# A change to a kernel

A Trainium2 kernel in Tile. Each change is traced through the code before it is run; then its result is given, and at the end why.

## The inputs

From the reference program:

~~~python
kernel_name = 'mk_sandwich_d1_jaxref_r4_4a7449'
_drawn_inputs = setup_inputs
def setup_inputs(seed: int=0):
    np.random.seed(seed)
    _w = jnp.asarray
    def _L0_attn_setup():
        import jax, jax.numpy as jnp
        import numpy as np
        import math
        HIDDEN = 512
        NUM_HEADS = 16
        HEAD_SIZE = HIDDEN // NUM_HEADS
        BATCH = 2
        SEQ = 512
        key = jax.random.key(seed)
        k_x, k_wq, k_bq, k_wo, k_bo = jax.random.split(key, 5)
        scale_in = 1.0 / math.sqrt(HIDDEN)
        return {'x': jax.random.normal(k_x, (BATCH, SEQ, HIDDEN), dtype=jnp.float32), 'Wqkv': jax.random.normal(k_wq, (HIDDEN, 3 * HIDDEN), dtype=jnp.float32) * scale_in, 'bqkv': jax.random.normal(k_bq, (3 * HIDDEN,), dtype=jnp.float32) * 0.01, 'Wo': jax.random.normal(k_wo, (HIDDEN, HIDDEN), dtype=jnp.float32) * scale_in, 'bo': jax.random.normal(k_bo, (HIDDEN,), dtype=jnp.float32) * 0.01}
    _L0_attn_in = _L0_attn_setup()
    def _L0_ffn_setup():
        import jax, jax.numpy as jnp
        import numpy as np
        ZERO_POINT = 128.0
        def _dequant(wq, scale):
            return (wq.astype(jnp.float32) - ZERO_POINT) * scale[:, None]
        key = jax.random.key(seed)
        ks = jax.random.split(key, 7)
        H, I = (512, 2048)
        B, S = (2, 512)
        hidden_state = jax.random.normal(ks[0], (B, S, H), dtype=jnp.float32)
        gate_w = jax.random.randint(ks[1], (I, H), 0, 64, dtype=jnp.int32)
        up_w = jax.random.randint(ks[2], (I, H), 0, 64, dtype=jnp.int32)
        down_w = jax.random.randint(ks[3], (H, I), 0, 64, dtype=jnp.int32)
        gate_scale = jax.random.uniform(ks[4], (I,), dtype=jnp.float32) * 0.02
        up_scale = jax.random.uniform(ks[5], (I,), dtype=jnp.float32) * 0.02
        down_scale = jax.random.uniform(ks[6], (H,), dtype=jnp.float32) * 0.02
        return {'hidden_state': hidden_state, 'gate_w': gate_w, 'gate_scale': gate_scale, 'up_w': up_w, 'up_scale': up_scale, 'down_w': down_w, 'down_scale': down_scale}
    _L0_ffn_in = _L0_ffn_setup()
    _d = {'L0_attn_x': _L0_attn_in['x'], 'L0_attn_Wqkv': _L0_attn_in['Wqkv'], 'L0_attn_bqkv': _L0_attn_in['bqkv'], 'L0_attn_Wo': _L0_attn_in['Wo'], 'L0_attn_bo': _L0_attn_in['bo'], 'L0_ffn_gate_w': _L0_ffn_in['gate_w'], 'L0_ffn_gate_scale': _L0_ffn_in['gate_scale'], 'L0_ffn_up_w': _L0_ffn_in['up_w'], 'L0_ffn_up_scale': _L0_ffn_in['up_scale'], 'L0_ffn_down_w': _L0_ffn_in['down_w'], 'L0_ffn_down_scale': _L0_ffn_in['down_scale']}
    _x0 = _d['L0_attn_x']
    _d['L0_attn_x'] = jax.random.normal(jax.random.fold_in(jax.random.key(seed), 1), (4, 1024, 512), dtype=_x0.dtype)
    del _x0
    return _d
def setup_inputs(seed=0):
    import zlib
    import numpy as np
    out = dict(_drawn_inputs(seed))
    spreads = {}
    factors = {}
    for name, (base, spread) in spreads.items():
        noise = np.random.default_rng([zlib.crc32(name.encode()), seed]).standard_normal(out[name].shape)
        drawn = base * np.exp(spread * noise) if base else spread * noise
        out[name] = jnp.asarray(drawn.astype(out[name].dtype))
    for name, factor in factors.items():
        out[name] = (out[name] * factor).astype(out[name].dtype)
    return out
~~~

## The kernel

This version passes the check below.

~~~python
import math
from contextlib import ExitStack
import concourse.bass as bass
import concourse.tile as tile
from concourse import mybir
from concourse.bass import ts
from concourse.masks import make_identity
from concourse._compat import with_exitstack
F32 = mybir.dt.float32
F32R = mybir.dt.float32r
BF16 = mybir.dt.bfloat16
I32 = mybir.dt.int32
AF = mybir.ActivationFunctionType
ALU = mybir.AluOpType
AX = mybir.AxisListType
P = 128
MASKED = -10000.0
ZERO_POINT = 128.0
EPS = 1e-5
EXACT = 4096.0 - ZERO_POINT
@with_exitstack
def tile_attn_ffn_sandwich(
    ctx: ExitStack,
    tc: tile.TileContext,
    x: bass.AP,
    wqkv: bass.AP,
    bqkv: bass.AP,
    wo: bass.AP,
    bo: bass.AP,
    gate_wt: bass.AP,
    gate_s: bass.AP,
    up_wt: bass.AP,
    up_s: bass.AP,
    down_wt: bass.AP,
    down_s: bass.AP,
    out: bass.AP,
):
    nc = tc.nc
    B, S, H = x.shape
    I = gate_wt.shape[1]
    HC = H // P
    D = 32
    HPB = P // D
    NJ = S // P
    NT = B * NJ
    IC = I // P
    GT = 4
    RSQ = 1.0 / math.sqrt(D)
    IB = 256
    pre = {}
    keep = ctx.enter_context(tc.tile_pool(name="keep", bufs=1))
    dram = ctx.enter_context(
        tc.tile_pool(name="between", bufs=1, space=bass.MemoryType.DRAM)
    )
    x2 = dram.tile([B, S, H], F32, tag="x2", name="x2")
    x3 = dram.tile([B, S, H], F32, tag="x3", name="x3")
    ident = keep.tile([P, P], F32, tag="ident", name="ident")
    make_identity(nc, ident)
    minus_half = keep.tile([P, 1], F32, tag="minus_half", name="minus_half")
    nc.gpsimd.memset(minus_half, -0.5)
    def mean_rstd(pool, tiles, name):
        n = len(tiles)
        mv = pool.tile([P, n, 2], F32, tag="mv", name=f"mv_{name}")
        for i, t in enumerate(tiles):
            st = pool.tile([P, 6], F32, tag="st", name=f"st_{name}_{i}")
            nc.vector.bn_stats(st, t)
            nc.vector.bn_aggr(mv[:, i, :], st)
        rs = pool.tile([P, n], F32, tag="rs", name=f"rs_{name}")
        nc.gpsimd.tensor_scalar_add(rs, mv[:, :, 1], EPS)
        nc.gpsimd.tensor_tensor(
            mv[:, :, 1], rs, minus_half.to_broadcast((P, n)), ALU.pow
        )
        return mv
    def normalized(dst, src, mv, i):
        nc.vector.tensor_scalar(
            dst, src, mv[:, i, 0:1], mv[:, i, 1:2], ALU.subtract, ALU.mult
        )
    def turned_load(dst, src):
        for k in range(4):
            nc.sync.dma_start(
                dst[k * 32 : (k + 1) * 32].rearrange("i c (a r) -> i c a r", r=32),
                src.rearrange("(a i) (c k r) -> k i c a r", i=32, k=4, r=32)[k],
            )
    def weight_blocks(k):
        return (
            gate_wt.rearrange("(c p) i -> p c i", p=P)[:, :, ts(k, IB)],
            up_wt.rearrange("(c p) i -> p c i", p=P)[:, :, ts(k, IB)],
            down_wt.rearrange("(k p) h -> p k h", p=P)[:, ts(k, IB // P), :],
        )
    with ExitStack() as actx:
        pctx = actx.enter_context(ExitStack())
        wproj = pctx.enter_context(tc.tile_pool(name="a_proj", bufs=1))
        pxn = pctx.enter_context(tc.tile_pool(name="a_xn", bufs=3))
        def right(name, bufs):
            return actx.enter_context(tc.tile_pool(name=name, bufs=bufs, side="right"))
        e1, e2, e3, p4 = right("a_e1", 1), right("a_e2", 2), right("a_e3", 3), right("a_4", 4)
        cpool = right("a_w", 1)
        p1, p2, p3 = right("a_1", 1), right("a_2", 2), right("a_3", 3)
        ppt = right("a_pt", 3)
        ps_st = actx.enter_context(
            tc.tile_pool(name="a_st", bufs=1, space=bass.MemoryType.PSUM)
        )
        ps_big = actx.enter_context(
            tc.tile_pool(name="a_big", bufs=2, space=bass.MemoryType.PSUM)
        )
        ps_acc = actx.enter_context(
            tc.tile_pool(name="a_acc", bufs=1, space=bass.MemoryType.PSUM)
        )
        ps_own = actx.enter_context(
            tc.tile_pool(name="a_own", bufs=1, space=bass.MemoryType.PSUM)
        )
        wsrc = wqkv.rearrange("(c p) n -> p c n", p=P)
        w_in = {}
        def load_w(hb, parts):
            for which in parts:
                t = wproj.tile([P, HC, P], F32, tag=f"w{which}{hb}", name=f"w{which}{hb}")
                o = which * H + hb * P
                nc.scalar.dma_start(t, wsrc[:, :, o : o + P])
                w_in[which, hb] = t
        wo_sb = cpool.tile([P, HC, H], F32, tag="wo", name="wo_sb")
        b_sb = cpool.tile([P, 3 * HC], F32, tag="b_in", name="b_sb")
        bo_sb = e1.tile([P, H], F32, tag="bo", name="bo_sb")
        nc.scalar.dma_start(b_sb, bqkv)
        load_w(0, range(2))
        rest = [lambda: load_w(0, [2])]
        for hb in range(1, HC):
            rest += [lambda hb=hb, k=k: load_w(hb, [k]) for k in range(3)]
        rest += [
            lambda: nc.scalar.dma_start(wo_sb, wo.rearrange("(c p) n -> p c n", p=P)),
            lambda: nc.scalar.dma_start(bo_sb, bo.to_broadcast((P, H))),
        ]
        bq_sb = cpool.tile([P, HC], F32, tag="bq", name="bq_sb")
        nc.vector.tensor_scalar_mul(bq_sb, b_sb[:, :HC], RSQ)
        ident_bf = cpool.tile([P, P], BF16, tag="ident_bf", name="ident_bf")
        nc.vector.tensor_copy(ident_bf, ident)
        bound = cpool.tile([P, P], F32, tag="bound", name="bound")
        nc.gpsimd.memset(bound, 3.0e38)
        nc.gpsimd.affine_select(
            out=bound, in_=bound, compare_op=ALU.is_ge, fill=MASKED, base=0,
            pattern=[[-1, P]], channel_multiplier=1,
        )
        zero = cpool.tile([P, 1], F32, tag="zero", name="zero")
        nc.gpsimd.memset(zero, 0.0)
        masked = cpool.tile([P, 1], F32, tag="masked", name="masked")
        nc.gpsimd.memset(masked, MASKED)
        ones = cpool.tile([P, D], F32, tag="ones", name="ones")
        nc.gpsimd.memset(ones, 1.0)
        ones_bf = cpool.tile([P, P], BF16, tag="ones_bf", name="ones_bf")
        nc.gpsimd.memset(ones_bf, 1.0)
        sel = cpool.tile([P, P], BF16, tag="sel", name="sel")
        nc.gpsimd.memset(sel, 0.0)
        for h in range(HPB):
            nc.gpsimd.memset(sel[h * D : h * D + 3, h * D : (h + 1) * D], 1.0)
        behind = e1.tile([P, S], F32, tag="behind", name="behind")
        nc.gpsimd.iota(
            behind, pattern=[[-1, S]], base=S - 1, channel_multiplier=0,
            allow_small_or_imprecise_dtypes=True,
        )
        vl = e1.tile([P, S + 1], F32, tag="vl", name="vl")
        nc.gpsimd.memset(vl[:, S : S + 1], 0.0)
        least = [
            cpool.tile([P, 4, HPB], F32, tag=f"least{g}", name=f"least{g}")
            for g in range(S // 512)
        ]
        for g, t in enumerate(least):
            nc.gpsimd.memset(t, -MASKED)
        nc.gpsimd.affine_select(
            out=least[-1], in_=least[-1], compare_op=ALU.is_gt, fill=3.0e38,
            base=4 * P - 1, pattern=[[-P, 4], [0, HPB]], channel_multiplier=-1,
        )
        left = cpool.tile([P, 4, HPB, D], F32, tag="left", name="left")
        nc.gpsimd.memset(left, 0.0)
        upper = left.bitcast(BF16)[:, :, :, 1::2]
        blocks = [
            src[r * P : (r + 1) * P, k * 512 : (k + 1) * 512]
            for src in (gate_wt, up_wt, down_wt)
            for r in range(src.shape[0] // P)
            for k in range(src.shape[1] // 512)
        ]
        fits = keep.tile([1, 1], I32, tag="fits", name="fits")
        greatest = keep.tile([P, len(blocks)], F32, tag="greatest", name="greatest")
        v_turned = dram.tile([B, HC, 2, P, 512], F32, tag="v_turned", name="v_turned")
        actx.enter_context(
            tc.manual_schedule(
                engines={
                    mybir.EngineType.PE, mybir.EngineType.Activation,
                    mybir.EngineType.DVE, mybir.EngineType.Pool, mybir.EngineType.SP,
                }
            )
        )
        G = S // 512
        steps = [(b, hb, g) for b in range(B) for hb in range(HC) for g in range(G)]
        at = {}
        n_periods = 0
        for step in steps:
            at[step] = n_periods
            n_periods += 4 * (step[2] + 1)
        direct = steps[-2:]
        WAIT = 1
        LEAD = 12
        state = {"p": -LEAD}
        begun = []
        def begin(ahead, f):
            begun.append((state["p"] + ahead, f))
        def begin_due():
            for t, f in [w for w in begun if w[0] <= state["p"]]:
                begun.remove((t, f))
                f()
        later = []
        def beside(shape, name, dtype=F32):
            state["banks"] = state.get("banks", 0) + 1
            first = state.get("first", False) and not state.get("last")
            state["first"] = False
            pool, tag = (ps_own, "own") if first else (ps_big, "big")
            return pool.tile(shape, dtype, tag=tag, name=name)
        def by_columns(out, pairs):
            for c, (lhsT, rhs) in enumerate(pairs):
                for k in range(P // D):
                    nc.tensor.matmul(
                        out[k * D : (k + 1) * D, :],
                        lhsT=lhsT[:, k * D : (k + 1) * D],
                        rhs=rhs,
                        start=(c == 0),
                        stop=(c == len(pairs) - 1),
                    )
        def maxima(step, jj, k, halves, alone=False):
            b, hb, g = step
            if ("nm", step) not in state:
                state["nm", step] = e3.tile(
                    [P, 2, 4, HPB], F32, tag="nm", name=f"nm_{b}_{hb}_{g}"
                )
            nm = state["nm", step]
            qT, kT = state["q", b, hb], state["k", b, hb]
            j = 4 * g + jj
            n = min((j + 1) * P - 512 * k, 512)
            for u in halves:
                pool, tag = (ps_st, "st") if alone and u else (ps_big, "big")
                sc = pool.tile(
                    [P, 2, 512], F32, tag=tag,
                    name=f"sc_{b}_{hb}_{j}_{k}_{u}",
                )
                for h in (2 * u, 2 * u + 1):
                    nc.tensor.matmul(
                        sc[:, h % 2, :n],
                        lhsT=qT[h * D : (h + 1) * D, ts(j, P)],
                        rhs=kT[h * D : (h + 1) * D, 512 * k : 512 * k + n],
                        start=True,
                        stop=True,
                    )
                if k == g:
                    nc.vector.tensor_tensor(
                        sc[:, :, n - P : n], sc[:, :, n - P : n],
                        bound.unsqueeze(1).to_broadcast((P, 2, P)), ALU.min,
                    )
                nc.vector.tensor_reduce(
                    nm[:, k, jj, 2 * u : 2 * u + 2], sc[:, :, :n], AX.X, ALU.max, negate=True
                )
        def shift_parts(step):
            g = step[2]
            nm = state["nm", step]
            m = nm[:, 0]
            if g:
                nc.vector.tensor_tensor(m, m, nm[:, 1], ALU.min)
            nc.vector.tensor_tensor(left[:, :, :, 0], m, least[g], ALU.min)
            for k in range(2):
                nc.vector.tensor_tensor(
                    left[:, :, :, k + 1], left[:, :, :, k], upper[:, :, :, k], ALU.subtract
                )
        def shift_rows(step):
            b, hb, g = step
            pm = beside([P, 4, P], f"pm_{b}_{hb}_{g}", BF16)
            for jj in range(4):
                nc.tensor.transpose(
                    pm[:, jj, :], upper[:, jj].rearrange("p h d -> p (h d)"), ident_bf
                )
            mT = p2.tile([P, 512], BF16, tag="mT", name=f"mT_{b}_{hb}_{g}")
            nc.scalar.copy(mT, pm.rearrange("p j n -> p (j n)"))
            state["mT", step] = mT
        def masked_part(step):
            b, hb, g = step
            mT = state["mT", step]
            pb = beside([P, 512], f"pb_{b}_{hb}_{g}")
            nc.tensor.matmul(pb, lhsT=sel, rhs=mT, start=True, stop=True)
            t1 = e2.tile([P, 512], F32, tag="t1", name=f"t1_{b}_{hb}_{g}")
            nc.scalar.activation(t1, pb, AF.Exp, bias=masked)
            t2 = e2.tile([P, 512], F32, tag="t2", name=f"t2_{b}_{hb}_{g}")
            def counts():
                if g == G - 1:
                    nc.gpsimd.memset(t1[:, 511:512], 0.0)
                nc.gpsimd.tensor_tensor(t2, behind[:, ts(g, 512)], t1, ALU.mult)
            def sums():
                nc.gpsimd.tensor_tensor(t1, t1, vl[:, 512 * g + 1 : 512 * g + 513], ALU.mult)
            def shared():
                sums()
                emitted["shared", step] = state["p"]
            later[:0] = (counts, shared)
            state["extra", step] = t1, t2
        def weights(step, c, halves):
            b, hb, g = step
            qT, kT, mT = state["q", b, hb], state["k", b, hb], state["mT", step]
            q0 = max(c * P, 512 * g)
            n = 512 * (g + 1) - q0
            st = {}
            for u in halves:
                pool, tag = (ps_big, "big") if u and len(halves) > 1 else (ps_st, "st")
                st[u] = pool.tile([P, 2, 512], F32, tag=tag, name=f"st_{b}_{hb}_{g}_{c}_{u}")
            heads = [h for u in halves for h in (2 * u, 2 * u + 1)]
            for h in heads:
                nc.tensor.matmul(
                    st[h // 2][:, h % 2, :n],
                    lhsT=ones_bf[h * D : h * D + 3, :],
                    rhs=mT[h * D : h * D + 3, 512 - n :],
                    start=True,
                    stop=False,
                )
            for h in heads:
                nc.tensor.matmul(
                    st[h // 2][:, h % 2, :n],
                    lhsT=kT[h * D : (h + 1) * D, ts(c, P)],
                    rhs=qT[h * D : (h + 1) * D, q0 : q0 + n],
                    start=False,
                    stop=True,
                )
            if ("pT", step, c) not in state:
                to_sum = c == 0
                state["pT", step, c] = (e2 if to_sum else ppt).tile(
                    [P, HPB, 512], F32, tag="sum" if to_sum else "pT", name=f"pT_{b}_{hb}_{g}_{c}"
                )
                if to_sum:
                    state["sum", step] = state["pT", step, c]
            for u in halves:
                pT = state["pT", step, c][:, 2 * u : 2 * u + 2, :]
                nc.scalar.activation(pT[:, :, :n], st[u][:, :, :n], AF.Exp)
                if c >= 4 * g:
                    nc.gpsimd.affine_select(
                        out=pT[:, :, :P], in_=pT[:, :, :P], compare_op=ALU.is_ge, fill=0.0,
                        base=0, pattern=[[0, 2], [1, P]], channel_multiplier=-1,
                    )
        def width(step, c):
            return 512 * (step[2] + 1) - max(c * P, 512 * step[2])
        def values(step, c):
            b, hb, g = step
            v, pT, n = state["vt", b, hb], state["pT", step, c], width(step, c)
            if c == 0:
                state["po"] = ps_acc.tile([P, 512], F32, tag="po", name=f"po_{b}_{hb}_{g}")
            if step in direct:
                if c == 0:
                    state["pd"] = ps_own.tile([P, 512], F32, tag="own", name=f"pd_{b}_{hb}_{g}")
                sums(state["pd"], pT, n, c == 0, c == 4 * g + 3)
            for h in range(HPB):
                nc.tensor.matmul(
                    state["po"][h * D : (h + 1) * D, 512 - n :],
                    lhsT=v[:, c, h * D : (h + 1) * D],
                    rhs=pT[:, h, :n],
                    start=(c == 0),
                    stop=(c == 4 * g + 3),
                )
        def sums(pd, pT, n, start=True, stop=True):
            for h in range(HPB):
                nc.tensor.matmul(
                    pd[h * D : (h + 1) * D, 512 - n :],
                    lhsT=ones,
                    rhs=pT[:, h, :n],
                    start=start,
                    stop=stop,
                )
        def add_up(step, c, wide):
            if c == 0 or c == 4 * step[2] + 3 or step in direct or wide != (c <= 4 * step[2]):
                return
            n = width(step, c)
            for k in range(0, HPB, 2):
                total, pT = (t[:, k : k + 2] for t in (state["sum", step], state["pT", step, c]))
                if wide:
                    nc.gpsimd.dma_start(total, pT, accum_op=ALU.add)
                else:
                    nc.gpsimd.tensor_tensor(
                        total[:, :, 512 - n :], total[:, :, 512 - n :], pT[:, :, :n], ALU.add
                    )
        def finish(step):
            b, hb, g = step
            if g == 0:
                state["o", b, hb] = (p2 if hb < HC - 1 else p1).tile(
                    [P, S], F32, tag=f"o{hb}", name=f"o_{b}_{hb}"
                )
            o = state["o", b, hb]
            t1, t2 = state.pop(("extra", step))
            assert ("shared", step) in emitted
            if step == steps[-1]:
                def quarter(k):
                    q, p, s = t1[:, ts(k, P)], o[:, ts(4 * g + k, P)], t2[:, ts(k, P)]
                    nc.vector.tensor_tensor(s, state["pd"][:, ts(k, P)], s, ALU.add)
                    nc.vector.reciprocal(s, s)
                    nc.vector.tensor_tensor(q, state["po"][:, ts(k, P)], q, ALU.add)
                    nc.vector.tensor_tensor(p, q, s, ALU.mult)
                quarter(0)
                for k in range(1, 4):
                    state["quarter", b, 4 * g + k - 1] = lambda k=k: quarter(k)
                return
            nc.vector.tensor_tensor(t1, state["po"], t1, ALU.add)
            state["quotients", step] = t1, t2
            if step in direct:
                quotients(step)
        def quotients(step):
            b, hb, g = step
            o = state["o", b, hb]
            t1, t2 = state.pop(("quotients", step))
            if step in direct:
                pd = state["pd"]
            else:
                pd = beside([P, 512], f"pd_{b}_{hb}_{g}")
                sums(pd, state.pop(("sum", step)), 512, True, False)
                sums(pd, state["pT", step, 4 * g + 3], P, False, True)
            nc.vector.tensor_tensor(t2, pd, t2, ALU.add)
            def divide(k):
                if k < 4:
                    nc.vector.reciprocal(t2[:, ts(k, P)], t2[:, ts(k, P)])
                if k > 0:
                    q = ts(k - 1, P)
                    nc.gpsimd.tensor_tensor(
                        o[:, ts(4 * g + k - 1, P)], t1[:, q], t2[:, q], ALU.mult
                    )
            for k in range(5):
                later.append(lambda k=k: divide(k))
        def ln_load(b, j):
            xr = e3.tile([P, H], F32, tag="xr", name=f"xr_{b}_{j}")
            nc.sync.dma_start(xr, x[b, j * P : (j + 1) * P, :])
            state["xr", b, j] = xr
        def ln_stats(b, j):
            state["mv", b, j] = mean_rstd(p4, [state["xr", b, j]], f"a{b}_{j}")
        def ln_norm(b, j):
            xn = e2.tile([P, H], F32, tag="xn", name=f"xn_{b}_{j}")
            normalized(xn, state.pop(("xr", b, j)), state.pop(("mv", b, j)), 0)
            state["xn", b, j] = xn
        def ln_turn(b, j):
            half, i = divmod(j, NJ // 2)
            if i == 0:
                state["xnT", b, half] = pxn.tile(
                    [P, HC, S // 2], F32, tag="xnT", name=f"xnT_{b}_{half}"
                )
            xn = state.pop(("xn", b, j))
            pt = beside([P, HC, P], f"xt_{b}_{j}")
            for c in range(HC):
                nc.tensor.transpose(pt[:, c, :], xn[:, ts(c, P)], ident)
            nc.scalar.copy(state["xnT", b, half][:, :, ts(i, P)], pt)
        def project(b, hb, which, q):
            xnT = state["xnT", b, q // 2]
            name = "qkv"[which], b, hb
            if name not in state:
                state[name] = (p3 if which < 2 else p1).tile(
                    [P, S], F32, tag=f"in{which}", name=f"in_{b}_{hb}_{which}"
                )
            pq = beside([P, 256], f"pq_{b}_{hb}_{which}_{q}")
            by_columns(
                pq, [(w_in[which, hb][:, c, :], xnT[:, c, ts(q % 2, 256)]) for c in range(HC)]
            )
            t = state[name][:, ts(q, 256)]
            if which == 0:
                nc.scalar.activation(t, pq, AF.Identity, bias=bq_sb[:, hb : hb + 1], scale=RSQ)
            else:
                bias = b_sb[:, which * HC + hb : which * HC + hb + 1]
                nc.scalar.activation(t, pq, AF.Identity, bias=bias)
        def turn_v(b, hb, half):
            if half == 0:
                state["vt", b, hb] = p2.tile([P, NJ, P], F32, tag="vt", name=f"vt_{b}_{hb}")
            vt = state["vt", b, hb][:, 4 * half : 4 * half + 4, :]
            nc.vector.transpose(
                vt, state["v", b, hb][:, ts(half, 512)].rearrange("p (c n) -> p c n", n=P)
            )
            kept = v_turned[b, hb, half]
            def back():
                for k in range(4):
                    nc.sync.dma_start(
                        vt[k * D : (k + 1) * D].rearrange("i c (h d) -> i c h d", d=D),
                        kept.rearrange("(h i) (c k d) -> k i c h d", i=D, k=4, d=D)[k],
                    )
            begin(1, lambda: nc.sync.dma_start(kept.rearrange("p (c n) -> p c n", n=P), vt))
            begin(2, back)
        def later_v(b, hb):
            nc.vector.tensor_tensor_scan(
                vl[:, S - 1 :: -1], state.pop(("v", b, hb))[:, ::-1],
                zero.to_broadcast((P, S)), 0.0, ALU.add, ALU.add,
            )
        def project_out(b, j, half):
            if half == 0:
                state.pop("keep_rows", lambda: None)()
                xo = e2.tile([P, H], F32, tag="xo", name=f"xo_{b}_{j}")
                nc.sync.dma_start(xo, x[b, j * P : (j + 1) * P, :])
                state["y"] = e2.tile([P, H], F32, tag="y", name=f"y_{b}_{j}"), xo
            y, xo = state["y"]
            py = beside([P, 256], f"py_{b}_{j}_{half}")
            by_columns(
                py, [(state["o", b, c][:, ts(j, P)], wo_sb[:, c, ts(half, 256)]) for c in range(HC)]
            )
            nc.vector.tensor_tensor(y[:, ts(half, 256)], py, bo_sb[:, ts(half, 256)], ALU.add)
            if half == 0 and ("quarter", b, j) in state:
                state.pop(("quarter", b, j))()
            if half == 1:
                if ("ymv", b, j - 1) in state:
                    store_out(b, j - 1)
                state["rows at", b, j] = state["p"]
                state["ymv", b, j] = mean_rstd(p4, [y], f"o{b}_{j}"), y, xo
        def store_out(b, j):
            mv, y, xo = state.pop(("ymv", b, j))
            normalized(y, y, mv, 0)
            nc.gpsimd.tensor_tensor(xo, xo, y, ALU.add)
            def keep_rows():
                if state.pop(("kept", b, j), None):
                    nc.sync.dma_start(x2[b, j * P : (j + 1) * P, :], xo)
            state["kept", b, j] = True
            state["keep_rows"] = keep_rows
            if state["p"] < n_periods - 2:
                begin(1, keep_rows)
            else:
                keep_rows()
        def look_load(n):
            if n < len(blocks):
                state["look", n] = e1.tile([P, 512], I32, tag="look", name=f"look_{n}")
                nc.sync.dma_start(state["look", n], blocks[n])
        def look(n):
            nc.vector.tensor_reduce(
                greatest[:, n : n + 1], state.pop(("look", n)), AX.X, ALU.max,
                apply_absolute_value=True,
            )
            begin(1, lambda: look_load(n + 1))
        def load_raw(k, what, place):
            shape = [P, IB // P, H] if what == "d" else [P, HC, IB]
            t = pre["stage"].tile(shape, I32, tag=f"raw_{place}", name=f"raw_{what}{k}")
            nc.sync.dma_start(t, weight_blocks(k)["gud".index(what)])
            return t
        def ffn_begin():
            pctx.close()
            pool = ctx.enter_context(tc.tile_pool(name="pre", bufs=1))
            tiles = {
                "gs": [P, IC], "us": [P, IC], "ds": [P, H], "rows": [P, GT, H],
                "hi": [P, HC, GT * P], "lo": [P, HC, GT * P],
                "g": [P, HC, IB], "u": [P, HC, IB], "d": [P, IB // P, H],
            }
            for k, shape in tiles.items():
                dtype = F32 if k in ("gs", "us", "ds", "rows") else F32R
                pre[k] = pool.tile(shape, dtype, tag=f"pre_{k}", name=f"pre_{k}")
            pre["stage"] = ctx.enter_context(tc.tile_pool(name="pre_raw", bufs=1))
            for i in range(GT):
                nc.sync.dma_start(pre["rows"][:, i, :], x2[0, i * P : (i + 1) * P, :])
            pre["raw"] = [load_raw(0, "g", 0), load_raw(0, "u", 1)]
            nc.sync.dma_start(pre["gs"], gate_s)
            nc.sync.dma_start(pre["us"], up_s)
            nc.sync.dma_start(pre["ds"], down_s.to_broadcast((P, H)))
        def ffn_stage(i):
            if i < GT:
                state["mv2", i] = mean_rstd(p4, [pre["rows"][:, i, :]], f"f{i}")
            if i > 1:
                xn = state.pop(("xn2", i - 2))
                pt = beside([P, HC, P], f"xt2_{i - 2}")
                for c in range(HC):
                    nc.tensor.transpose(pt[:, c, :], xn[:, ts(c, P)], ident)
                hi, lo = (pre[k][:, :, ts(i - 2, P)] for k in ("hi", "lo"))
                nc.scalar.copy(hi, pt)
                nc.vector.tensor_tensor(lo, pt, hi, ALU.subtract)
            if 0 < i <= GT:
                xn = e2.tile([P, H], F32, tag="xn", name=f"xn2_{i - 1}")
                normalized(xn, pre["rows"][:, i - 1, :], state.pop(("mv2", i - 1)), 0)
                state["xn2", i - 1] = xn
            if i < 3:
                k = "gud"[i]
                nc.vector.tensor_scalar_add(pre[k], pre["raw"].pop(0), -ZERO_POINT)
                pre["raw"].append(load_raw(*((0, "d", 0), (1, "u", 1), (1, "g", 0))[i]))
            if i == 3:
                pre["raw"].reverse()
        def check_weights():
            pf = beside([P, P], "pf")
            most = p4.tile([P, 1], F32, tag="most", name="most")
            nc.vector.tensor_reduce(most, greatest, AX.X, ALU.max)
            nc.tensor.transpose(pf[:1, :], most, ident)
            top = p4.tile([1, 1], F32, tag="top", name="top")
            nc.vector.tensor_reduce(top, pf[:1, :], AX.X, ALU.max)
            nc.vector.tensor_scalar(fits, top, EXACT, None, ALU.is_le)
        FULL = 1.75
        lanes = {k: [] for k in ("qk", "v", "out")}
        whole = {k: [] for k in ("rows", "ln", "turn", "scan")}
        emitted = {}
        def put(lane, cost, due, ready, f, *args):
            lane.append((cost, due, ready, f, args))
        def count(what):
            emitted[what] = emitted.get(what, 0) + 1
        def in_piece(b, hb, which, q):
            project(b, hb, which, q)
            count(("v" if which == 2 else "qk", b, hb))
        def ln_stage(b, j):
            if j < NJ:
                ln_load(b, j)
            if 0 <= j - 1 < NJ:
                ln_stats(b, j - 1)
            if 0 <= j - 2 < NJ:
                ln_norm(b, j - 2)
            if 0 <= j - 3 < NJ:
                ln_turn(b, j - 3)
            count(("ln", b))
        def normed(b, q):
            return emitted.get(("ln", b), 0) >= NJ // 2 * (q // 2 + 1) + 3
        def turn_piece(b, hb, half):
            turn_v(b, hb, half)
            if half:
                free = emitted.get(("shared", steps[steps.index((b, hb, 0)) - 1]), -99) + 2
                put(whole["scan"], 0, at[b, hb, 0] - 1, lambda p: p >= free, later_v, b, hb)
        NQ = S // 256
        for b in range(B):
            here, after = at[b, 0, 0], at[b, 0, 0] + n_periods // B
            for j in range(NJ + 3):
                put(whole["ln"], 0, here - 24,
                    lambda p, b=b, j=j, t=here - 46: p >= t and (
                        j - 3 < NJ // 2 or b == 0 or emitted.get(("v", b - 1, HC - 1), 0) >= 2
                    ),
                    ln_stage, b, j)
            for hb in range(HC):
                i = at[b, hb, 0]
                for q in range(NQ):
                    for which in range(2):
                        put(lanes["qk"], FULL, i - LEAD - 1 + (4 if q >= NQ // 2 else 0),
                            lambda p, b=b, i=i, q=q: p >= i - 24 and normed(b, q),
                            in_piece, b, hb, which, q)
                early = 2 if (b, hb) == (B - 1, HC - 1) else 0
                for q in range(NQ):
                    put(lanes["v"], FULL, i - 5 - 2 * early,
                        lambda p, b=b, i=i - early, q=q: p >= i - 11 and normed(b, q),
                        in_piece, b, hb, 2, q)
                for half in range(2):
                    put(whole["turn"], 0, i - 2,
                        lambda p, b=b, hb=hb, half=half, n=NQ // 2 * (half + 1):
                            emitted.get(("v", b, hb), 0) >= n
                            and (not half or at[b, hb, 0] == 0
                                 or ("shared", steps[steps.index((b, hb, 0)) - 1]) in emitted),
                        turn_piece, b, hb, half)
            for j in range(NJ):
                for half in range(2):
                    due = after + 39
                    put(lanes["out"], FULL, min(due, n_periods - 1 if j < 4 else n_periods + 9),
                        lambda p, t=after - 4 + WAIT if j < 4 else after + 4 + WAIT: p >= t,
                        project_out, b, j, half)
            put(lanes["out"], 0.1, due + 1,
                lambda p, b=b: state.get(("rows at", b, NJ - 1), p) < p, store_out, b, NJ - 1)
        def heads(of, p):
            return sorted(
                (lane[0][1], k) for k, lane in of.items() if lane and lane[0][2](p)
            )
        def piece(lane):
            cost, due, ready, f, args = lane.pop(0)
            f(*args)
            return cost
        spare = [0.0]
        def rate(p):
            may = sorted(w[:2][::-1] for lane in lanes.values() for w in lane if w[2](p))
            got = total = 0.0
            for due, cost in may:
                total += cost
                got = max(got, total / max(due + 1 - p, 1))
            if p < at[1, 0, 0] - 4:
                return got
            left = sum(w[0] for lane in lanes.values() for w in lane if w[1] < n_periods)
            return max(got, left / max(n_periods - p, 1))
        def fill(p, most):
            while most > 0:
                ahead = heads(lanes, p)
                if not ahead:
                    spare[0] = min(spare[0], FULL)
                    return
                due, k = ahead[0]
                if spare[0] < lanes[k][0][0] / 2 and due > p:
                    return
                spare[0] -= piece(lanes[k])
                state["filled"] = p
                most -= 1
        def fill_whole(p):
            ahead = sorted(heads(whole, p), key=lambda h: h[1] not in ("rows", "scan"))
            banks = state.get("banks", 0)
            if ahead:
                piece(whole[ahead[0][1]])
            return state.get("banks", 0) > banks
        while emitted.get(("ln", 0)) != NJ + 3:
            piece(whole["ln"])
            if emitted["ln", 0] >= NJ:
                rest.pop(0)()
            turned = emitted["ln", 0] - 3
            if turned > 0 and turned % 2 == 0:
                for _ in range(2):
                    piece(lanes["qk"])
        assert emitted["qk", 0, 0] == 2 * NQ
        units = []
        for step in steps:
            g = step[2]
            units += [(step, jj, 0) for jj in range(4) if g]
            units += [(step, jj, g) for jj in (3, 2, 1, 0)]
        tiles = [(step, c) for step in steps for c in range(4 * (step[2] + 1))]
        ends = {at[step] + 4 * (step[2] + 1) + WAIT: step for step in steps[:-2]}
        looks = iter(range(len(blocks)))
        look_load(0)
        for p in range(-LEAD, n_periods + 1):
            unit = units[p + LEAD] if p + LEAD < len(units) else None
            now = tiles[p] if 0 <= p < n_periods else None
            before = tiles[p - 1] if p >= 1 else None
            spare[0] = max(spare[0], -FULL / 2) + rate(p)
            if rest:
                rest.pop(0)()
            state["last"] = bool(before) and before[0] in direct
            state["p"] = p
            begin_due()
            if before:
                add_up(*before, wide=True)
            for u in range(2):
                state["first"] = True
                if now and (unit or u == 0):
                    weights(*now, [u] if unit else range(2))
                if unit and now:
                    maxima(*unit, [1 - u])
                elif unit and u == 0:
                    maxima(*unit, range(2), alone=True)
                if before and u == 1:
                    add_up(*before, wide=False)
                if later:
                    later.pop(0)()
                if u == 1 and p in ends:
                    quotients(ends[p])
                if u == 0:
                    narrow = unit and now and now[1] - 4 * now[0][2] > 1
                    if before and not narrow:
                        values(*before)
                        if before[1] == 4 * before[0][2] + 3:
                            finish(before[0])
                    if not fill_whole(p) and (
                        not now or now[1] - 4 * now[0][2] > 1 or spare[0] > 1.5 * FULL
                    ):
                        fill(p, 1)
                if narrow and u == (state.get("filled") == p):
                    values(*before)
                    narrow = False
            if unit and unit[1:] == (0, unit[0][2]):
                shift_parts(unit[0])
                put(whole["rows"], 0, p, lambda q, p=p: q > p + 1, shift_rows, unit[0])
            if now and now[1] == 1:
                put(whole["rows"], 0, p + 1, lambda q, p=p: q > p, masked_part, now[0])
            if p < 0 and state.get("filled") != p:
                spare[0] = max(spare[0], FULL / 2)
            if unit and now and now[1] - 4 * now[0][2] > 1 and state.get("filled") != p:
                spare[0] = max(spare[0], FULL / 2)
            fill(p, 9)
            if p >= 0 and p % 3 == 0:
                n = next(looks, None)
                if n is not None:
                    look(n)
            if p > at[B - 1, HC - 1, 0] - LEAD and not pre and not (lanes["qk"] or lanes["v"]):
                ffn_begin()
                for i in range(GT + 2):
                    put(whole["ln"], 0, n_periods, lambda q, t=p + 3 + i: q >= t, ffn_stage, i)
                put(whole["ln"], 0, n_periods, lambda q: True, check_weights)
        for k in ("rows", "ln", "turn", "scan"):
            assert not whole[k], (k, len(whole[k]))
        while later:
            later.pop(0)()
        assert next(looks, None) is None and pre
        state["p"] = n_periods + 9
        begin_due()
        while lanes["out"]:
            piece(lanes["out"])
        assert not begun
        assert not any(lanes.values()), lanes
    def ffn(exact):
        MM = F32R if exact else F32
        with ExitStack() as fctx:
            fctx.enter_context(
                tc.manual_schedule(
                    engines={
                        mybir.EngineType.PE, mybir.EngineType.Activation,
                        mybir.EngineType.DVE, mybir.EngineType.Pool,
                    }
                )
            )
            def pool(name, bufs, **kw):
                return fctx.enter_context(
                    tc.tile_pool(name=name, bufs=bufs, reuse_waits="tile", **kw)
                )
            wpool = pool("f_w", 1)
            p1 = pool("f_1", 1)
            p3 = pool("f_3", 3)
            p2 = pool("f_2", 2)
            p4 = pool("f_4", 4)
            spool = pool("f_stage", 3)
            e1 = pool("f_e", 1)
            ps_acc = pool("f_acc", 1, space=bass.MemoryType.PSUM)
            ps_gu = pool("f_gu", 4, space=bass.MemoryType.PSUM)
            gs_sb, us_sb, ds_sb = pre["gs"], pre["us"], pre["ds"]
            gw, uw, dw = [], [], []
            def load_blocks(k):
                shapes = [P, HC, IB], [P, HC, IB], [P, IB // P, H]
                given = (pre["raw"] if k == 1 else [None] * 2) + [None]
                for blocks, what, src, shape, raw in zip(
                    (gw, uw, dw), "gud", weight_blocks(k), shapes, given
                ):
                    if raw is None:
                        raw = spool.tile(shape, I32, tag="raw", name=f"raw_{what}{k}")
                        nc.sync.dma_start(raw, src)
                    w = wpool.tile(shape, MM, tag=f"{what}{k}", name=f"{what}{k}")
                    nc.vector.tensor_scalar_add(w, raw, -ZERO_POINT)
                    blocks.append(w)
            rows, means, xns, normed = {}, {}, {}, {}
            def load_rows(t0):
                b, j = divmod(t0, NJ)
                t = pre["rows"]
                if t0 // GT % 2:
                    t = p1.tile([P, GT, H], F32, tag="x2", name=f"x2_{t0}")
                rows[t0] = [t[:, i, :] for i in range(GT)]
                for i, row in enumerate(rows[t0]):
                    nc.sync.dma_start(row, x2[b, (j + i) * P : (j + i + 1) * P, :])
            def layernorm_means(t0, tiles):
                mv = mean_rstd(p4, [rows[t0][i] for i in tiles], f"f{t0 + tiles[0]}")
                for k, i in enumerate(tiles):
                    means[t0 + i] = mv, k
            def layernorm_tile(t0, i):
                if i == 0:
                    if exact and t0 // GT % 2 == 0:
                        normed[t0] = [pre["hi"], pre["lo"]]
                    else:
                        normed[t0] = [
                            (p1 if exact else p2).tile(
                                [P, HC, GT * P], MM, tag=f"xnT2{k}", name=f"xnT2{k}_{t0}"
                            )
                            for k in range(1 + exact)
                        ]
                xn = p2.tile([P, H], F32, tag="xn2", name=f"xn2_{t0 + i}")
                normalized(xn, rows[t0][i], *means[t0 + i])
                b, j = divmod(t0 + i, NJ)
                kept = x3[b, j * P : (j + 1) * P, :]
                nc.sync.dma_start(kept, xn)
                xr = p2.tile([P, HC, P], F32, tag="xr2", name=f"xr2_{t0 + i}")
                turned_load(xr, kept)
                xns[t0 + i] = xr
            def layernorm_turn(t0, i):
                xr = xns.pop(t0 + i)
                pt = e1.tile([P, HC, P], F32, tag="pt2", name=f"xt2_{t0 + i}")
                nc.vector.transpose(pt, xr)
                parts = [t[:, :, ts(i, P)] for t in normed[t0]]
                nc.scalar.copy(parts[0], pt)
                if exact:
                    nc.vector.tensor_tensor(parts[1], pt, parts[0], ALU.subtract)
            def gate_up(t0, i):
                pg = ps_gu.tile([P, 512], F32, tag="gu", name=f"pg_{t0}_{i}")
                pu = ps_gu.tile([P, 512], F32, tag="gu", name=f"pu_{t0}_{i}")
                xnT = normed[t0]
                for dst, w in ((pg, gw), (pu, uw)):
                    for c in range(HC):
                        for k, part in enumerate(xnT):
                            nc.tensor.matmul(
                                dst,
                                lhsT=w[i * P // IB][:, c, ts(i % (IB // P), P)],
                                rhs=part[:, c, :],
                                start=(c == 0 and k == 0),
                                stop=(c == HC - 1 and k == len(xnT) - 1),
                            )
                s = p2.tile([P, 512], F32, tag="s", name=f"s_{t0}_{i}")
                nc.scalar.activation(s, pg, AF.Silu, scale=gs_sb[:, i : i + 1])
                h = (p2 if exact else p3).tile([P, 512], F32, tag="h", name=f"h_{t0}_{i}")
                nc.vector.scalar_tensor_tensor(
                    h, pu, us_sb[:, i : i + 1], s, ALU.mult, ALU.mult
                )
                if not exact:
                    return [h]
                parts = [
                    p3.tile([P, 512], F32R, tag=f"h{k}", name=f"h{k}_{t0}_{i}")
                    for k in range(2)
                ]
                nc.scalar.copy(parts[0], h)
                nc.vector.tensor_tensor(parts[1], h, parts[0], ALU.subtract)
                return parts
            acc = {}
            def down(t0, i, h, tiles=range(GT)):
                if i == 0:
                    acc[t0] = [
                        ps_acc.tile([P, H], F32, tag=f"acc{t}", name=f"acc_{t0}_{t}")
                        for t in range(GT)
                    ]
                for t in tiles:
                    for k, part in enumerate(h):
                        nc.tensor.matmul(
                            acc[t0][t],
                            lhsT=part[:, ts(t, P)],
                            rhs=dw[i * P // IB][:, i % (IB // P), :],
                            start=(i == 0 and k == 0),
                            stop=(i == IC - 1 and k == len(h) - 1),
                        )
            def empty(t0, i):
                if i == 0:
                    out_y[t0] = e1.tile([P, GT, H], F32, tag="y2", name=f"y2_{t0}"), {}
                nc.vector.tensor_tensor(out_y[t0][0][:, i, :], acc[t0][i], ds_sb, ALU.mult)
            def measure(t0, i):
                y, mv = out_y[t0]
                mv[i] = mean_rstd(p4, [y[:, i, :]], f"y{t0 + i}")
            def store(t0, i, last=False):
                y, mv = out_y[t0]
                b, j = divmod(t0 + i, NJ)
                normalized(y[:, i, :], y[:, i, :], mv[i], 0)
                add = nc.vector if last else nc.gpsimd
                add.tensor_tensor(y[:, i, :], y[:, i, :], rows[t0][i], ALU.add)
                nc.sync.dma_start(out[b, j * P : (j + 1) * P, :], y[:, i, :])
            out_y = {}
            if exact:
                for blocks, k in (gw, "g"), (uw, "u"), (dw, "d"):
                    blocks.append(pre[k])
                rows[0] = [pre["rows"][:, i, :] for i in range(GT)]
                normed[0] = [pre["hi"], pre["lo"]]
            else:
                load_rows(0)
                layernorm_means(0, range(GT))
                for i in range(GT):
                    layernorm_tile(0, i)
                    layernorm_turn(0, i)
                load_blocks(0)
            kept = []
            for t0 in range(0, NT, GT):
                for i in range(IC):
                    kept.append((t0, i, gate_up(t0, i)))
                    if t0 == 0 and i % 2 == 0 and i < IC - 2:
                        load_blocks(i // 2 + 1)
                    was, nxt = t0 - GT, t0 + GT
                    if was >= 0 and 1 <= i <= 2:
                        for t in (2 * i - 2, 2 * i - 1):
                            measure(was, t)
                    if was >= 0 and 2 <= i <= 5:
                        store(was, i - 2)
                    if nxt < NT and i == 5:
                        load_rows(nxt)
                    if nxt < NT and i == 7:
                        layernorm_means(nxt, range(GT))
                    if nxt < NT and 0 <= i - 10 < GT:
                        layernorm_turn(nxt, i - 10)
                    if nxt < NT and 0 <= i - 8 < GT:
                        layernorm_tile(nxt, i - 8)
                    if len(kept) > 1 and (nxt < NT or i < IC - 2):
                        done = kept.pop(0)
                        down(*done)
                        if done[1] == IC - 1:
                            for t in range(GT):
                                empty(done[0], t)
            t0 = NT - GT
            for t in range(GT + 1):
                if t < GT:
                    for step in kept[:-1]:
                        down(*step, [t])
                if t > 0:
                    down(*kept[-1], [t - 1])
                    if t > 1:
                        empty(t0, t - 2)
                        measure(t0, t - 2)
                    if t > 2:
                        store(t0, t - 3)
            empty(t0, GT - 1)
            measure(t0, GT - 1)
            store(t0, GT - 2, last=True)
            store(t0, GT - 1, last=True)
    all_fit = nc.values_load(fits, min_val=0, max_val=1)
    with tc.If(all_fit == 1) as branch:
        ffn(True)
    with branch.Else():
        ffn(False)
def kernel(**inputs):
    import numpy as np
    import concourse.bacc as bacc
    from concourse.bass_utils import run_bass_kernel_spmd
    a = {k: np.asarray(v) for k, v in inputs.items()}
    x = a["L0_attn_x"]
    columns = lambda v: np.ascontiguousarray(v.reshape(-1, P).T)
    row = lambda v: np.ascontiguousarray(v.reshape(1, -1))
    given = {
        "x": x,
        "wqkv": a["L0_attn_Wqkv"],
        "bqkv": columns(a["L0_attn_bqkv"]),
        "wo": a["L0_attn_Wo"],
        "bo": row(a["L0_attn_bo"]),
        "gate_wt": np.ascontiguousarray(a["L0_ffn_gate_w"].T),
        "gate_s": columns(a["L0_ffn_gate_scale"]),
        "up_wt": np.ascontiguousarray(a["L0_ffn_up_w"].T),
        "up_s": columns(a["L0_ffn_up_scale"]),
        "down_wt": np.ascontiguousarray(a["L0_ffn_down_w"].T),
        "down_s": row(a["L0_ffn_down_scale"]),
    }
    nc = bacc.Bacc("TRN2", target_bir_lowering=False, num_devices=1)
    arrays, args = {}, []
    for name, v in given.items():
        v = np.ascontiguousarray(v)
        arrays[f"in_{name}"] = v
        args.append(
            nc.dram_tensor(f"in_{name}", v.shape, mybir.dt.from_np(v.dtype), kind="ExternalInput").ap()
        )
    args.append(nc.dram_tensor("out_0", x.shape, F32, kind="ExternalOutput").ap())
    with tile.TileContext(nc) as tc:
        tile_attn_ffn_sandwich(tc, *args)
    r = run_bass_kernel_spmd(nc, [arrays], core_ids=[0])
    return r.results[0]["out_0"]
~~~

## The check

Each version is built for the chip and then run in the instruction-level simulator with its race detector on. The run must end, and the outputs must be finite and agree with the reference within bounds. A version can fail by a data race, a semaphore race, a deadlock, NaN or inf, wrong values, a read of memory that it has not written, or a refusal by the build. The simulator fills memory that was never written with NaN and refuses most reads of bytes that still belong to an earlier tile. Tile gives a tile its slot at its first write; tiles of one tag take their slots in the order in which the code first writes them, while other ready work may be reordered; a deadlock over slots is found when the kernel is built.

## Change 1, to the kernel above

~~~diff
--- before.py
+++ after.py
@@ -476,10 +476,17 @@
             begin(1, lambda: nc.sync.dma_start(kept.rearrange("p (c n) -> p c n", n=P), vt))
             begin(2, back)
         def later_v(b, hb):
-            nc.vector.tensor_tensor_scan(
-                vl[:, S - 1 :: -1], state.pop(("v", b, hb))[:, ::-1],
-                zero.to_broadcast((P, S)), 0.0, ALU.add, ALU.add,
-            )
+            v, n = state.pop(("v", b, hb)), S // 4
+            def part(k):
+                a, e = k * n, (k + 1) * n
+                nc.vector.tensor_tensor_scan(
+                    vl[:, e - 1 : (a - 1 if a else None) : -1],
+                    v[:, e - 1 : (a - 1 if a else None) : -1],
+                    zero.to_broadcast((P, n)), vl[:, e : e + 1] if k < 3 else 0.0,
+                    ALU.add, ALU.add,
+                )
+            for k in (3, 2, 1, 0):
+                later.append(lambda k=k: part(k))
         def project_out(b, j, half):
             if half == 0:
                 state.pop("keep_rows", lambda: None)()
~~~

### Trace

1. The diff has one hunk, in `later_v`. One scan over `vl[:, S - 1 :: -1]` on VectorE becomes four scans of n = 256 columns. Each is appended to `later` as a closure instead of being issued on the spot. Parts 2, 1, 0 take `vl[:, e : e + 1]` as initial value. Touched: `vl` (e1, [P,1025]), the `v` tile (pool p1, tag `in2`, bufs=1), and the list `later`. No PSUM bank or space changes.

2. Indices. Part 3 writes columns 1023..768 from 0.0. Part 2 writes 767..512 starting from `vl[:,768]`, and part 0 uses slice 255::-1 with `vl[:,256]`. Output and initial value never overlap. The parts are appended in order 3,2,1,0, so each initial value was written by the part before. The Trainium skill names a pointer scalar for `tensor_tensor_scan`, and all operands sit in SBUF at partition 0. VectorE read-after-write needs a semaphore (the skill's DRAIN warning), which Tile generates. The arithmetic is the same chain.

3. Timetable. G = 2, so a head block takes 12 periods: at = 0, 12, 24, 36 for b=0 and 48.. for b=1. `later` gives two closures per period, one per u. `quotients` runs at 12h+5 and 12h+13 in u=1 and appends five divides. `masked_part` inserts `counts, shared` at the front, normally at 12h+2 and 12h+6. A new `v` may be projected from `p >= i - 11`, that is 12h+1 for the next block.

4. Ordinary block (h=0 preparing block 1). `shared` of (0,0,1) runs at 7, so `free` = 9. At 9, u=0 pops the fifth divide and then the scan piece appends four parts: part 3 at 9 u=1, parts 2 and 1 at 10, part 0 at 11 u=0. That precedes both `masked_part` at 14 and the next `v` at 13. Nothing fails here.

5. Is block (0,3), at=36, as early? The `ln` stages of b=1 for j = 7..10 wait for two `v` pieces of (0,3). Their due is 24, ahead of the turns' due of 34. So the piece rate decides.

6. Run `rate`/`fill`, pieces costing 1.75. Before 0, one piece per period finishes v(0,0) and qk(0,1). From 0 the pieces fall at 1,2,3,5 (v(0,1)), 6,7,9,10,11,12,13,14 (qk(0,2)), 15,17,18,19 (v(0,2)). At 17 the rate is 5.25/3 = 12.25/7 = 19.25/11 = 1.75, and it stays 1.75, one piece a period: qk(0,3) at 20..27, since its last four are due 27. At 25 v(0,3) adds 12.25/7 = 1.75, again one piece. So v(0,3) falls at 28, 29, 30, 31.

7. `fill_whole` gives one whole piece per period. Two `v` pieces exist from 29. At 29 `shift_rows` of (0,3,0) goes (unit at 27, ready after 28); at 30 `masked_part` of (0,2,1). The four `ln` stages take 31..34. The turn halves take 35 and 36. At 37 `shift_rows` of (0,3,1) (due 35) ties with the scan (due 35), and "rows" sorts before "scan". The scan piece runs at 38. In the old code that still issued the scan there, ahead of `masked_part` at 39.

8. Now `later` after the change. `quotients` of (0,2,1) appended five divides at 37 u=1. At 38 u=0 divide 0 pops, then the four parts are appended behind divides 1..4. 38 u=1: divide 1. 39 u=0: divide 2, then `masked_part` puts `counts, shared` in front. 39 u=1: counts; 40 u=0: `sums`; 40 u=1: divide 3; 41 u=0: divide 4; 41 u=1: part 3; 42 u=0: part 2; then `masked_part` of (0,3,1) inserts two more; 43 u=1: part 1; 44 u=0: part 0.

9. Does `sums` at 40 read the wrong `vl`? Yes, block 2's suffix sums. But t1 is `exp(pb + MASKED)` with pb = minus the row maximum, about exp(-10000), which is 0. The stale `vl` is finite, so the product is 0. The misordering alone does not move the output on these inputs.

10. Does the delay meet the one-slot `v` tile? The next tile, v(1,0), is ready from 37 and due 43. Pieces: at 32 the four ready qk(1,0) give 7/4 = 1.75, so 32..35; the last four (after `ln` completes at 34) 36..39; at 37 the sums are 5.25/3, 12.25/7 and 19.25/11, all 1.75. So v(1,0) is projected at 40, 41, 42, 43. At 40 spare is about 2.48, below 1.5 * FULL, so it comes from `fill(p, 9)` at the end of the period. Its `nc.scalar.activation(t, pq, AF.Identity, bias=bias)` is the first write of tag `in2` in a slot that v(0,3) still holds until part 0 at 44.

11. Can ScalarE simply wait? `manual_schedule` lists PE, Activation, DVE, Pool and SP, so each keeps code order. ScalarE stops at the end of 40. In period 41 both unit and tile exist, so `weights(*now, [u])` runs per half and takes `ps_st` tag "st", bufs=1, each time. At 41 u=1 the PE matmuls need that slot back from the u=0 tile, whose reader is the `AF.Exp` queued on ScalarE behind the stopped activation. PE stops. `maxima` at 41 u=1 follows on PE, and its `tensor_reduce` on DVE needs those matmuls. Part 3 and, further on, part 0 sit on DVE behind that reduce.

12. The ring: ScalarE's v(1,0) write waits for part 0's read; part 0 is behind `maxima`; `maxima` is behind PE's weights; those wait for an Exp behind the v(1,0) write. No line releases v(0,3) earlier: `state.pop` only removes the Python key, while the closures hold the tile.

13. Other blocks. (1,0) starts its scan about 46 and (1,2) at 69, with part 0 at 71 u=0 just before the earliest v(1,3) fill. These stay in order.

14. Weighing. The misordered `sums` is harmless numerically. The slot ring follows from fixed code order, independent of run timing, and is met when the schedule is built. The forecast is a deadlock over the `in2` slot at block (0,3).

Verdict before the run: it deadlocks (chance of passing: 8 in 100).

### Result

The version deadlocked.

~~~text
DeadlockException: Deadlock detected!
Tile look_15_3298 (needed by I-3299, InstDMACopy from kernel.py::525) is waiting for a slot of tag 'look' of pool 'a_e1' (bufs=1); all of that tag's slots are held by look_14_3129.
Tile in_1_0_2_3162 (needed by I-3180, InstActivation from kernel.py::461) is waiting for a slot of tag 'in2' of pool 'a_1' (bufs=1); all of that tag's slots are held by in_0_3_2_2444.
Tile pm_1_0_0_3198 (needed by I-3199, InstMatmult from kernel.py::273) is waiting for a slot of tag 'own' of pool 'a_own' (bufs=1); all of that tag's slots are held by pq_1_0_2_0_3163.
If the tiles on a line above must be live at the same time, raise bufs= for their tag or give some of them another tag.
  line 999, in kernel: with tile.TileContext(nc) as tc:
~~~

## Trying a fix

Steps 8, 10, 11 and 12 already found this: `in_1_0_2` is v(1,0), which needs the single `in2` slot of pool `a_1`, while `in_0_3_2` is v(0,3), kept by the queued `part(0)`. The `look` and `pm_1_0_0` lines are engines stopped behind it. Pending parts must be issued before the next v write and before `sums`.

~~~diff
--- before.py
+++ after.py
@@ -292,4 +292,5 @@
                 nc.gpsimd.tensor_tensor(t1, t1, vl[:, 512 * g + 1 : 512 * g + 513], ALU.mult)
             def shared():
+                scan_rest()
                 sums()
                 emitted["shared", step] = state["p"]
@@ -447,4 +448,6 @@
             name = "qkv"[which], b, hb
             if name not in state:
+                if which == 2:
+                    scan_rest()
                 state[name] = (p3 if which < 2 else p1).tile(
                     [P, S], F32, tag=f"in{which}", name=f"in_{b}_{hb}_{which}"
@@ -476,4 +479,9 @@
             begin(1, lambda: nc.sync.dma_start(kept.rearrange("p (c n) -> p c n", n=P), vt))
             begin(2, back)
+        scans = []
+        def scan_rest():
+            for f in [w for w in later if w in scans]:
+                later.remove(f)
+                f()
         def later_v(b, hb):
             v, n = state.pop(("v", b, hb)), S // 4
@@ -486,6 +494,6 @@
                     ALU.add, ALU.add,
                 )
-            for k in (3, 2, 1, 0):
-                later.append(lambda k=k: part(k))
+            scans[:] = [lambda k=k: part(k) for k in (3, 2, 1, 0)]
+            later.extend(scans)
         def project_out(b, j, half):
             if half == 0:
~~~

At period 40, `shared` now issues all four parts before `sums`, so v(0,3) has its last reader before ScalarE writes v(1,0), and `vl` is current. Removing the parts from `later` leaves the divides and the `shared` assertion at their old places. Elsewhere the parts still go one by one. No tile or space is added. The remaining risk is an order in another block, or the scan's tensor initial value. Chance of passing: 88 in 100.

The patched version passed the check.

The passing run confirms that the deadlock is gone and that the outputs agree; the patched version was not run on a chip. The patch cures the fault. It gives up the spreading where `scan_rest` flushes: at block (0,3) the four parts go out together. Neither call was tested alone; by recount `shared` already empties the queue there. The cause counts step 11 as having found this, yet `pm_1_0_0` waits on `own`, not "st".

## Why change 1 failed

The deciding rule is slots plus code order: a one-slot tag needs the last read of the old tile to come, in each engine's code order, before whatever waits on the next tile's first write. It comes from bufs=1, `manual_schedule` and the message. Before the change `later_v` issued the whole scan at once, at 38 for block (0,3), so no read of `v` stayed in `later`.

On a chip. The build stops while the instructions are being ordered, so no program exists and nothing reaches a chip.

The trace in hindsight. The forecast before the first run was right. Steps 8 and 10 decided it: part 0 at 44 against an `in2` write traced to 40.

Step 11 is false in where TensorE stops: it puts "PE stops" at 41 u=1 on "st". The message has `pm_1_0_0` waiting on `own`, held by `pq_1_0_2_0`, the input of the stopped activation; `shift_rows` is ready at 41 and runs in u=0, earlier. Step 12 closes the ring at the same place: "those wait for an Exp". That wait is in the code, but TensorE stops before it reaches it. The rest of the ring holds.

Step 9's `sums` ahead of the scan was never run, since the build stopped; in the patched version `shared` calls `scan_rest` first. Step 13's periods for b=1 and the spare figure in step 10 stay unsettled.

To carry over. When immediate work that reads a one-slot tile is moved into a queue drained one item at a time, count the queue's backlog at the worst block and compare the last read with the next tile's first write. Then follow which engines stand behind that write in code order.
